# Reassignment of PSUM banks and the matching waits in the pipelined sparse path of a five-layer graph-attention kernel

A Trainium2 kernel in raw Bass, reviewed for correctness before it was run.

## The reference

~~~python
import numpy as np
import jax
import jax.numpy as jnp
def _softmax(x, axis=-1):
    return jax.nn.softmax(x, axis=axis)
def _gelu(x):
    return jax.nn.gelu(x, approximate=True)
def _silu(x):
    return jax.nn.silu(x)
def _sigmoid(x):
    return jax.nn.sigmoid(x)
def _layernorm(x, axis=-1, eps=1e-05):
    m = jnp.mean(x, axis=axis, keepdims=True)
    v = jnp.var(x, axis=axis, keepdims=True)
    return (x - m) / jnp.sqrt(v + eps)
def _scatter_add(tgt, idx, src, axis=0):
    return tgt.at[idx].add(src)
def _segment_sum(src, seg, n):
    return jax.ops.segment_sum(src, seg, n)
kernel_name = 'mk_adj_resnorm_d4_adj_r2_5a3117'
def setup_inputs(seed: int=0):
    np.random.seed(seed)
    _w = jnp.asarray
    def _rec_inputs():
        import jax
        import jax.numpy as jnp
        _gk = jax.random.key(seed)
        x = -0.001547 + 1.001 * jax.random.normal(jax.random.fold_in(_gk, 1), (8192, 64), jnp.float32)
        _a = jax.random.bernoulli(jax.random.fold_in(_gk, 2), 0.000244141, (8192, 8192))
        _a = jnp.logical_or(_a, jnp.swapaxes(_a, -1, -2))
        _a = jnp.logical_or(_a, jnp.eye(8192, dtype=bool))
        adj = _a.astype(jnp.int32)
        return (x, adj)
    x, adj = _rec_inputs()
    def _L0_gnn_setup():
        import jax, jax.numpy as jnp
        import numpy as np
        N = 2048
        C = 64
        GDEP = 2
        HID = 32
        ALPHA = 0.2
        NEG_INF = jnp.float32(-9000000000000000.0)
        def _gat_layer(h, adj_mask, W_l, lw, lb, a):
            Wh = h @ W_l
            L1, L2 = (lw[:C], lw[C:])
            u = Wh @ L1 @ a
            v = Wh @ L2 @ a
            c = lb @ a
            e = jax.nn.leaky_relu(u + v.T + c, negative_slope=ALPHA)
            scores = jnp.where(adj_mask, e, NEG_INF)
            att = jax.nn.softmax(scores, axis=1)
            return jax.nn.elu(att @ Wh)
        key = jax.random.key(seed)
        ks = jax.random.split(key, 8)
        x = jax.random.normal(ks[0], (N, C), jnp.float32)
        adj = jax.random.randint(ks[1], (N, N), 0, 2, jnp.int32)
        W = jax.random.normal(ks[2], (GDEP, C, C), jnp.float32) / np.sqrt(C)
        lin_w = jax.random.normal(ks[3], (GDEP, 2 * C, HID), jnp.float32) / np.sqrt(2 * C)
        lin_b = jnp.zeros((GDEP, HID), jnp.float32)
        attn = jax.random.normal(ks[4], (GDEP, HID, 1), jnp.float32) / np.sqrt(HID)
        mlp_w = jax.random.normal(ks[5], ((GDEP + 1) * C, C), jnp.float32) / np.sqrt((GDEP + 1) * C)
        mlp_b = jnp.zeros((C,), jnp.float32)
        return dict(x=x, adj=adj, W=W, lin_w=lin_w, lin_b=lin_b, attn=attn, mlp_w=mlp_w, mlp_b=mlp_b)
    _L0_gnn_all = _L0_gnn_setup()
    _L0_gnn_in = {k: v for k, v in _L0_gnn_all.items() if k in ('W', 'lin_w', 'lin_b', 'attn', 'mlp_w', 'mlp_b')}
    del _L0_gnn_all
    def _L1_gnn_setup():
        import jax, jax.numpy as jnp
        import numpy as np
        N = 10000
        F = 64
        O = 64
        key = jax.random.key(seed)
        k1, k2, k3 = jax.random.split(key, 3)
        x = jax.random.normal(k1, (N, F), dtype=jnp.float32)
        adj = jax.random.randint(k2, (N, N), 0, 2, dtype=jnp.int32)
        stdv = float(np.sqrt(6.0 / (2 * F + O)))
        weight = jax.random.uniform(k3, (2 * F, O), dtype=jnp.float32, minval=-stdv, maxval=stdv)
        bias = jnp.zeros((O,), dtype=jnp.float32)
        return {'x': x, 'adj': adj, 'weight': weight, 'bias': bias}
    _L1_gnn_all = _L1_gnn_setup()
    _L1_gnn_in = {k: v for k, v in _L1_gnn_all.items() if k in ('weight', 'bias')}
    del _L1_gnn_all
    def _L2_gnn_setup():
        import jax, jax.numpy as jnp
        import numpy as np
        N = 6144
        IN_C = 64
        OUT_C = 64
        NEG_INF = -1000000000.0
        key = jax.random.key(seed)
        k1, k2, k3, k4 = jax.random.split(key, 4)
        x = jax.random.normal(k1, (N, IN_C), dtype=jnp.float32)
        edge_index = jax.random.randint(k2, (N, N), 0, 2, dtype=jnp.int32)
        weight_w = jax.random.normal(k3, (IN_C, OUT_C), dtype=jnp.float32) * (1.0 / np.sqrt(IN_C))
        weight_a = jax.random.normal(k4, (2 * OUT_C, 1), dtype=jnp.float32) * (1.0 / np.sqrt(OUT_C))
        bias = jnp.zeros((OUT_C,), dtype=jnp.float32)
        return {'x': x, 'edge_index': edge_index, 'weight_w': weight_w, 'weight_a': weight_a, 'bias': bias}
    _L2_gnn_all = _L2_gnn_setup()
    _L2_gnn_in = {k: v for k, v in _L2_gnn_all.items() if k in ('weight_w', 'weight_a', 'bias')}
    del _L2_gnn_all
    def _L3_gnn_setup():
        import jax, jax.numpy as jnp
        import numpy as np
        ALPHA = 0.2
        NEG_INF = -9000000000000000.0
        key = jax.random.key(seed)
        k1, k2, k3, k4 = jax.random.split(key, 4)
        N, F_IN, F_OUT = (512, 64, 64)
        h = jax.random.normal(k1, (N, F_IN), dtype=jnp.float32)
        adj = jax.random.randint(k2, (N, N), 0, 2, dtype=jnp.int32)
        lim_W = 1.414 * np.sqrt(6.0 / (F_IN + F_OUT))
        W = jax.random.uniform(k3, (F_IN, F_OUT), minval=-lim_W, maxval=lim_W, dtype=jnp.float32)
        lim_a = 1.414 * np.sqrt(6.0 / (2 * F_OUT + 1))
        a = jax.random.uniform(k4, (2 * F_OUT, 1), minval=-lim_a, maxval=lim_a, dtype=jnp.float32)
        return {'h': h, 'adj': adj, 'W': W, 'a': a}
    _L3_gnn_all = _L3_gnn_setup()
    _L3_gnn_in = {k: v for k, v in _L3_gnn_all.items() if k in ('W', 'a')}
    del _L3_gnn_all
    return {'x': x, 'adj': adj, 'L0_gnn_W': _L0_gnn_in['W'], 'L0_gnn_lin_w': _L0_gnn_in['lin_w'], 'L0_gnn_lin_b': _L0_gnn_in['lin_b'], 'L0_gnn_attn': _L0_gnn_in['attn'], 'L0_gnn_mlp_w': _L0_gnn_in['mlp_w'], 'L0_gnn_mlp_b': _L0_gnn_in['mlp_b'], 'L1_gnn_weight': _L1_gnn_in['weight'], 'L1_gnn_bias': _L1_gnn_in['bias'], 'L2_gnn_weight_w': _L2_gnn_in['weight_w'], 'L2_gnn_weight_a': _L2_gnn_in['weight_a'], 'L2_gnn_bias': _L2_gnn_in['bias'], 'L3_gnn_W': _L3_gnn_in['W'], 'L3_gnn_a': _L3_gnn_in['a']}
def reference(x, adj, L0_gnn_W, L0_gnn_lin_w, L0_gnn_lin_b, L0_gnn_attn, L0_gnn_mlp_w, L0_gnn_mlp_b, L1_gnn_weight, L1_gnn_bias, L2_gnn_weight_w, L2_gnn_weight_a, L2_gnn_bias, L3_gnn_W, L3_gnn_a):
    import jax
    import jax.numpy as jnp
    def _L0_gnn_ref(x, adj, W, lin_w, lin_b, attn, mlp_w, mlp_b):
        import jax, jax.numpy as jnp
        import numpy as np
        N = 2048
        C = 64
        GDEP = 2
        HID = 32
        ALPHA = 0.2
        NEG_INF = jnp.float32(-9000000000000000.0)
        def _gat_layer(h, adj_mask, W_l, lw, lb, a):
            Wh = h @ W_l
            L1, L2 = (lw[:C], lw[C:])
            u = Wh @ L1 @ a
            v = Wh @ L2 @ a
            c = lb @ a
            e = jax.nn.leaky_relu(u + v.T + c, negative_slope=ALPHA)
            scores = jnp.where(adj_mask, e, NEG_INF)
            att = jax.nn.softmax(scores, axis=1)
            return jax.nn.elu(att @ Wh)
        mask = adj > 0
        h = x
        outs = [h]
        for i in range(GDEP):
            h = ALPHA * x + (1.0 - ALPHA) * _gat_layer(h, mask, W[i], lin_w[i], lin_b[i], attn[i])
            outs.append(h)
        ho = jnp.concatenate(outs, axis=-1)
        return ho @ mlp_w + mlp_b
    def _L1_gnn_ref(x, adj, weight, bias):
        import jax, jax.numpy as jnp
        import numpy as np
        N = 10000
        F = 64
        O = 64
        a = (adj == 1).astype(x.dtype)
        deg = jnp.sum(a, axis=1, keepdims=True)
        x1 = a @ x / deg
        n_x = jnp.concatenate([x1, x], axis=1)
        return n_x @ weight + bias
    def _L2_gnn_ref(x, edge_index, weight_w, weight_a, bias):
        import jax, jax.numpy as jnp
        import numpy as np
        N = 6144
        IN_C = 64
        OUT_C = 64
        NEG_INF = -1000000000.0
        wh = x @ weight_w
        a_src = weight_a[:OUT_C, 0]
        a_dst = weight_a[OUT_C:, 0]
        e = (wh @ a_src)[:, None] + (wh @ a_dst)[None, :]
        e = jax.nn.leaky_relu(e, negative_slope=0.01)
        scores = jnp.where(edge_index > 0, e, NEG_INF)
        attention = jax.nn.softmax(scores, axis=1)
        out = attention @ wh
        return out + bias
    def _L3_gnn_ref(h, adj, W, a):
        import jax, jax.numpy as jnp
        import numpy as np
        ALPHA = 0.2
        NEG_INF = -9000000000000000.0
        F_OUT = W.shape[1]
        Wh = h @ W
        a1, a2 = (a[:F_OUT, 0], a[F_OUT:, 0])
        e = (Wh @ a1)[:, None] + (Wh @ a2)[None, :]
        e = jax.nn.leaky_relu(e, negative_slope=ALPHA)
        scores = jnp.where(adj > 0, e, jnp.float32(NEG_INF))
        attention = jax.nn.softmax(scores, axis=1)
        h_prime = attention @ Wh
        return jax.nn.elu(h_prime)
    x = _layernorm(x + _L0_gnn_ref(x, adj, L0_gnn_W, L0_gnn_lin_w, L0_gnn_lin_b, L0_gnn_attn, L0_gnn_mlp_w, L0_gnn_mlp_b), axis=-1)
    x = _layernorm(x + _L1_gnn_ref(x, adj, L1_gnn_weight, L1_gnn_bias), axis=-1)
    x = _layernorm(x + _L2_gnn_ref(x, adj, L2_gnn_weight_w, L2_gnn_weight_a, L2_gnn_bias), axis=-1)
    x = _layernorm(x + _L3_gnn_ref(x, adj, L3_gnn_W, L3_gnn_a), axis=-1)
    return x
_drawn_inputs = setup_inputs
def setup_inputs(seed=0):
    import zlib
    import numpy as np
    out = dict(_drawn_inputs(seed))
    spreads = {'L0_gnn_lin_b': (0.0, 0.8),
     'L0_gnn_mlp_b': (0.0, 0.1),
     'L1_gnn_bias': (0.0, 0.1),
     'L2_gnn_bias': (0.0, 0.1)}
    factors = {}
    for name, (base, spread) in spreads.items():
        noise = np.random.default_rng([zlib.crc32(name.encode()), seed]).standard_normal(out[name].shape)
        drawn = base * np.exp(spread * noise) if base else spread * noise
        out[name] = jnp.asarray(drawn.astype(out[name].dtype))
    for name, factor in factors.items():
        out[name] = (out[name] * factor).astype(out[name].dtype)
    return out
~~~

## The kernel before

This version failed with a data race:

~~~text
PsumBankConflict: PSUM bank conflict (core 0): PE WRITE(ps) and the earlier DVE READ(ps) both use PSUM bank 4, partitions 0-31, and nothing orders them: the earlier instruction is DVE instruction #1422 and engine PE is only synchronized with DVE instructions through #1418. Two engines may not access one 2048-byte PSUM bank within the same 32-partition quadrant at the same time, reads included and whether or not their bytes overlap (here partitions 0-127 on DVE and 0-127 on PE): the bank is one single-ported RAM per partition and the hardware does not arbitrate. On trn2 the NEFF runs to completion and NRT reports TRAINIUM_NC_ERROR_TYPE_PSUM_COLLISION (NRT_EXEC_COMPLETED_WITH_ERR, code 1004), a colliding read can return corrupted data and a colliding Activation or DVE write is mostly dropped; measured for every pairing of a PE write, an Activation read or write and a DVE read or write in one block, clean across quadrants and across banks. Order the two with a semaphore wait, or put them on different banks. (neuron-cc's scheduler fences such pairs, in a pass concourse does not run; Tile serializes the accesses to each PSUM bank.)
Prior Instruction I-14067 : DVE TensorTensor wait:S[epi_step]>=2 out=[dt.float32@arena_set+21142:[[25640, 128], [1, 256]]] in=[dt.float32@arena_set+21142:[[25640, 128], [1, 256]], dt.float32@ps_set+2152:[[4096, 128], [66, 4], [1, 64]]] op=AluOpType.add  update:S[epi_step]++1
[cut]
~~~

Parts that the change does not touch are left out, as marked.

~~~python
from contextlib import ExitStack
import numpy as np
import concourse.bass as bass
from concourse import mybir
F32 = mybir.dt.float32
BF16 = mybir.dt.bfloat16
I32 = mybir.dt.int32
ALU = mybir.AluOpType
ACT = mybir.ActivationFunctionType
AX = mybir.AxisListType.X
P = 128
N = 8192
C = 64
NT = N // P
TC = C + 2
RC = TC + C
UT = 4
NU = NT // UT
NGR = NU
NQ = 4
QC = N // NQ
SLOTS = 16
CH = 5
CAP = CH * P
GW = 1024
GB = N // GW
BIG = 1.0e30
TB = 4
NB = NT // TB
NEG = 9.0e15
EPS = 1e-5
HID = 32
LW = SLOTS + 2
ARENA = 25640
L0_MIX = 0.2
SLOPE = [0.2, 0.2, None, 0.01, 0.2]
NL = len(SLOPE)
MLP2 = NL * RC
WT = MLP2 + C
A2 = WT + 4 * (C + 1)
LT = A2 + 4
AV = LT + 2 * 2 * C
LB = AV + 2
BLOB = LB + 2 * (C + 1)
WT_OF = {0: 0, 1: 1, 3: 2, 4: 3}
# ... lines 46 to 53 left out
def build(nc, x_in, adj_in, blob_in, out):
    adj_t = adj_in.rearrange("(t p) j -> t p j", p=P)
    with ExitStack() as ctx:
        def sb(name, shape, dt):
            return ctx.enter_context(nc.sbuf_tensor(name, shape, dt))
        def sem(name):
            return ctx.enter_context(nc.semaphore(name))
        x = sb("nodes", [P, NT, C], F32)
        res = sb("res", [P, NT, C], F32)
        hid = sb("hid", [P, NT, C], F32)
        tab = sb("tab", [P, NT, TC], F32)
        own = sb("own", [P, NT], F32)
        w = sb("w", [P, BLOB], F32)
# ... lines 67 to 74 left out
        def take(n, dt=F32):
            words = n * (2 if dt == BF16 else 4) // 4
            view = arena[:, Place.at:Place.at + words]
            Place.at += words
            assert Place.at <= ARENA, Place.at
            return view if dt == F32 else view.bitcast(dt)
        vb = take(N)
        s = take(2 * N).rearrange("p (a j) -> p a j", a=2)
# ... lines 83 to 87 left out
        keyb = take(GW)
        keys = take(UT * SLOTS).rearrange("p (k s) -> p k s", k=UT)
        ki, gi = take(UT * SLOTS, I32), take(UT * SLOTS, I32)
        bits = take(GB * UT * SLOTS, I32).rearrange("p (b n) -> p b n", b=GB)
        cand = take(UT * GB * SLOTS).rearrange("p (k b s) -> p k b s", k=UT, b=GB)
        dtmp = take(P, BF16)
        valid = take(UT * SLOTS).rearrange("p (k s) -> p k s", k=UT)
        deg4, end4 = take(UT), take(UT)
        lst = take(UT * LW).rearrange("p (k s) -> p k s", k=UT)
        mtmp = take(CAP)
        mf = take(2 * CAP).rearrange("p (a e) -> p a e", a=2)
        oh = take(UT * CH * SLOTS).rearrange("p (e s) -> p e s", s=SLOTS)
        idx1 = take(UT * CH)
        iota = take(CAP)
# ... lines 102 to 105 left out
        posc = take(CH)
        rs = take(NT * NQ).rearrange("p (t r) -> p t r", r=NQ)
        rsum, tot, bad, base_of, endall, deg, dgb = (take(NT) for _ in range(7))
        badn = take(1)
        dg = take(NT)
        vbias = take(NT * SLOTS).rearrange("p (t s) -> p t s", s=SLOTS)
        idx = take(NT * CH, I32)
        rowi, slot = take(NT * CH), take(NT * CH)
        ixs = take(2 * UT * CH, I32).rearrange("p (a e) -> p a e", a=2)
        feat = take(2 * UT * CH * TC).rearrange("p (a e c) -> p a e c", a=2, c=TC)
        mb = arena[:, 0:UT * CAP]
        st = arena[:, UT * CAP:3 * UT * CAP].rearrange("p (a e i) -> p a e i", a=2, i=P)
        q = take(UT * CH * SLOTS).rearrange("p (e s) -> p e s", s=SLOTS)
        vs = take(UT * SLOTS).rearrange("p (k s) -> p k s", k=UT)
        vself, vmax, zr, zs, ws = (take(UT) for _ in range(5))
        um = take(2 * UT).rearrange("p (k a) -> p k a", a=2)
        we = take(UT * CH)
        rd = take(UT)
        part = take(UT * C).rearrange("p (k c) -> p k c", c=C)
        flag = sb("flag", [P, 1], I32)
        stage = take(2 * UT * C).rearrange("p (b k c) -> p b k c", b=2, c=C)
        eb, sq = (take(UT * C).rearrange("p (k c) -> p k c", c=C) for _ in range(2))
        mean, var, yr, yt = (take(UT) for _ in range(4))
        yi = take(UT, I32)
        UE, AG = UT * SLOTS, UT * SLOTS + 2 * UT * CH
        ps = ctx.enter_context(nc.psum_tensor("ps", [P, 8, 512], F32))
        tables = [nc.dram_tensor(f"table{k}", (N, TC), F32, kind="Internal").ap() for k in range(2)]
        x_loaded = sem("x_loaded")
        w_loaded = sem("w_loaded")
        const_made = sem("const_made")
        vec_const = sem("vec_const")
        w_mm = sem("w_mm")
        w_cp = sem("w_cp")
        staged = sem("staged")
        t_turned = sem("t_turned")
        xt_copied = sem("xt_copied")
        proj_done = sem("proj_done")
        proj_used = sem("proj_used")
        nodes_ready = sem("nodes_ready")
        diag_made = sem("diag_made")
        vb_summed = sem("vb_summed")
        vb_ready = sem("vb_ready")
        adj_loaded = [sem(f"adj_loaded{r}") for r in range(NQ)]
        conv_loaded = [sem(f"conv_loaded{r}") for r in range(NQ)]
        sparse_const = sem("sparse_const")
        converted = sem("converted")
        diag_cut = sem("diag_cut")
        folded = sem("folded")
        code_used = sem("code_used")
# ... lines 155 to 177 left out
        mt_turned = sem("mt_turned")
        mb_copied = sem("mb_copied")
        epi_step = sem("epi_step")
        self_in = sem("self_in")
# ... lines 182 to 185 left out
        sum_mm = sem("sum_mm")
        sum_used = sem("sum_used")
        adj_used = sem("adj_used")
        z_ready = sem("z_ready")
# ... lines 190 to 201 left out
        GATS = [l for l in range(NL) if SLOPE[l] is not None]
        ELUS = [0, 1, 4]
        LAYER_OF = {0: 0, 1: 1, 2: None, 3: 2, 4: 3, 5: 4}
        AFTER = {0: [1], 1: [2, 3], 2: [4], 3: [5], 4: [6]}
        def gats_before(l):
            return sum(k < l for k in GATS)
        def unit_no(n, g):
            return {0: g, 1: g + NGR, 2: g * 2 + 2 * NGR, 3: g * 2 + (2 * NGR + 1)}[n] if n < 4 else g + n * NGR
        def buffer_of(n, b):
            return n - 2 if n in (2, 3) else b
        def elu_no(l, g):
            return g + ELUS.index(l) * NGR
        def group_of(tensor, g):
            return tensor[:, bass.ds(g * UT, UT), :]
        @block.sync
        def _(sp):
# ... lines 218 to 240 left out
            with sp.If(dense):
                for l in range(NL):
                    def load(t, first):
                        for h in range(NQ):
# ... lines 245 to 253 left out
            with sp.Else():
# ... lines 255 to 257 left out
                with sp.Fori(0, NGR) as g:
                    store_result(g)
                sp.wait_ge(table_stored, NL * NGR * 16)
            sp.wait_ge(out_stored, NGR * 16)
        @block.gpsimd
# ... lines 263 to 314 left out
        def _(pe):
            pe.wait_ge(w_loaded, 16)
            pe.wait_ge(const_made, 5)
            for l in range(2):
                for k in range(2):
                    mm = pe.matmul(ps[0:C, 0, 2 * l + k:2 * l + k + 1], w[0:HID, LT + (2 * l + k) * C:LT + (2 * l + k + 1) * C],
                                   w[0:HID, AV + l:AV + l + 1], start=True, stop=True)
            mm.then_inc(w_mm, 1)
            pe.wait_ge(w_cp, 1)
            for l in GATS:
                o = ps[0:C + 1, 1 + WT_OF[l], 0:2]
                rhs = a2[:, l, :] if l < 2 else w[0:C, A2 + 2 * (l - 3):A2 + 2 * (l - 2)]
                lhs = w[0:C, WT + WT_OF[l] * (C + 1):WT + (WT_OF[l] + 1) * (C + 1)]
                mm = pe.matmul(o, lhs, rhs, start=True, stop=(l >= 2))
                if l < 2:
                    mm = pe.matmul(ps[0:C + 1, 1 + WT_OF[l], 1:2], w[0:HID, LB + l * (C + 1):LB + (l + 1) * (C + 1)],
                                   w[0:HID, AV + l:AV + l + 1], start=False, stop=True)
            mm.then_inc(w_mm, 1)
            pe.wait_ge(w_cp, 2)
            def turn(n, g, b):
                u = unit_no(n, g)
                pe.wait_ge(staged, u + 1)
                if not (isinstance(u, int) and u == 0):
                    pe.wait_ge(xt_copied, u)
                for k in range(UT):
                    mm = pe.matmul(ps[0:C, 7, k * P:(k + 1) * P], stage[:, buffer_of(n, b), k, :], ident[:, :],
                                   start=True, stop=True)
                mm.then_inc(t_turned, 1)
            def product(n, g, b):
                u = unit_no(n, g)
                pe.wait_ge(xt_copied, u + 1)
                if not (isinstance(u, int) and u == 0):
                    pe.wait_ge(proj_used, u)
                l = LAYER_OF[n]
                rhs, cols = (w[0:C + 1, MLP2:MLP2 + C], C) if l is None else (w[0:C + 1, l * RC:(l + 1) * RC], RC)
                for k in range(UT):
                    mm = pe.matmul(ps[:, 2 + k // 2, (k % 2) * RC:(k % 2) * RC + cols],
                                   xt[:, buffer_of(n, b), k * P:(k + 1) * P], rhs, start=True, stop=True)
                mm.then_inc(proj_done, 1)
            def spread(l):
                base = gats_before(l) * NU
# ... lines 356 to 366 left out
            def aggregate(l):
                if SLOPE[l] is not None:
                    spread(l)
                def tile(t, b, first):
                    if SLOPE[l] is None:
                        pe.wait_ge(m_ready, t + 1)
                    else:
                        pe.wait_ge(p_ready, t + (gats_before(l) * NT + 1))
                    tb = t * NB + l * NT * NB
                    def turned(g):
                        if not (first and g < 2):
                            pe.wait_ge(pt_copied, tb + (g - 1))
                        for k in range(TB):
                            j = g * TB + k
                            mm = pe.transpose(ps[:, g % 2, k * P:(k + 1) * P], s[:, b, j * P:(j + 1) * P], ident[:, :])
                        mm.then_inc(p_turned, 1)
                    def summed(g):
                        pe.wait_ge(pt_copied, tb + (g + 1))
                        for k in range(TB):
                            j = g * TB + k
                            mm = pe.matmul(ps[:, 2 + b, 0:TC], pt[:, g % 2, k * P:(k + 1) * P], tab[:, j, :],
                                           start=(j == 0), stop=(j == NT - 1))
                        mm.then_inc(pt_used, 1)
                    turned(0)
                    if not (l == 0 and isinstance(t, int) and t < 2):
                        pe.wait_ge(agg_used, t + (l * NT - 1))
                    for g in range(NB):
# ... lines 394 to 401 left out
            def fold(t, b, first):
                pe.wait_ge(diag_cut, t + 1)
                if not first:
                    pe.wait_ge(code_used, t)
                for k in range(GB):
                    for h in range(2):
                        mm = pe.matmul(ps[:, h, :], sid[:, k, :], ab[:, b, k * GW + h * 512:k * GW + (h + 1) * 512],
                                       start=(k == 0), stop=(k == GB - 1))
                mm.then_inc(folded, 1)
            def lists(g, first):
                pe.wait_ge(deg_ready, g + 1)
                if not first:
                    pe.wait_ge(lists_ready, g)
                pe.matmul(ps[:, 4, 0:UT], below, deg4, start=True, stop=True).then_inc(base_mm, 1)
                for k in range(UT):
                    pe.wait_ge(mf_ready, g * UT + (k + 1))
                    for c in range(CH):
                        mm = pe.matmul(ps[:, 5, (k * CH + c) * LW:(k * CH + c + 1) * LW],
                                       mf[:, k % 2, c * P:(c + 1) * P], lst[:, k, :], start=True, stop=True)
                    mm.then_inc(list_mm, 1)
            def build_group(g, first, last):
                for k in range(UT):
                    if not (last and k == UT - 1):
                        fold(g * UT + (k + 1), (k + 1) % 2, False)
                lists(g, first)
            def sparse(l):
                gat = SLOPE[l] is not None
                banks = [6] if l == 0 else [6, 0]
                def turned_rows(g, b):
                    pe.wait_ge(st_ready, g + (l * NGR + 1))
                    for c in range(CH):
                        m = g * CH + (gats_before(l) * NGR * CH + c)
                        if not (isinstance(m, int) and m < 2):
                            pe.wait_ge(mb_copied, m + (1 - len(banks)) if l > 0 else m)
                        elif m == 1 and l == 0:
                            pe.wait_ge(mb_copied, 1)
                        for k in range(UT):
                            mm = pe.transpose(ps[:, banks[c % len(banks)], k * P:(k + 1) * P],
                                              st[:, b, c * UT + k, :], ident[:, :])
                        mm.then_inc(mt_turned, 1)
                def turn_of(g, i, b, first, last):
                    if gat:
                        gn = g + (gats_before(l) * NGR + 1)
                        pe.wait_ge(q_ready, gn)
                        for k in range(UT):
                            for c in range(CH):
                                e = k * CH + c
                                mm = pe.matmul(ps[:, 4, k * SLOTS:(k + 1) * SLOTS], st[:, b, e, :], q[:, e, :],
                                               start=(c == 0), stop=(c == CH - 1))
                        mm.then_inc(vp_mm, 1)
                        pe.wait_ge(mb_copied, g * CH + (gats_before(l) * NGR + 1) * CH)
                        pe.wait_ge(um_ready, gn)
                        for e in range(UT * CH):
                            mm = pe.matmul(ps[:, 4, UE + e * 2:UE + (e + 1) * 2], mb[:, e * P:(e + 1) * P], um[:, e // CH, :],
                                           start=True, stop=True)
                        mm.then_inc(um_mm, 1)
                    if not first and l < NL - 1:
                        turn(AFTER[l][0], g - 1, 1 - b)
                        product(AFTER[l][0], g - 1, 1 - b)
                    if gat:
                        pe.wait_ge(fs_ready, gn)
                    else:
                        pe.wait_ge(st_ready, g + (l * NGR + 1))
                        pe.wait_ge(gathered[b], i * (16 * UT * CH) + (l * (NGR // 2) + 1) * 16 * UT * CH)
                        if not first:
                            pe.wait_ge(sum_used, g + l * NGR)
                    for k in range(UT):
                        for c in range(CH):
                            e = k * CH + c
                            mm = pe.matmul(ps[:, 4, AG + k * TC:AG + (k + 1) * TC], st[:, b, e, :], feat[:, b, e, :],
                                           start=(c == 0), stop=(c == CH - 1))
                    mm.then_inc(sum_mm, 1)
                    if gat and not last:
                        turned_rows(g + 1, 1 - b)
                    if l == 1 and not first:
                        turn(3, g - 1, 1 - b)
                        product(3, g - 1, 1 - b)
                if gat:
                    turned_rows(0, 0)
                turn_of(0, 0, 0, True, False)
                turn_of(1, 0, 1, False, False)
                with pe.Fori(1, NGR // 2 - 1) as i:
                    for b in range(2):
                        turn_of(2 * i + b, i, b, False, False)
                for b in range(2):
                    turn_of(NGR - 2 + b, NGR // 2 - 1, b, False, b == 1)
                if l < NL - 1:
                    for n in AFTER[l]:
                        turn(n, NGR - 1, 1)
                        product(n, NGR - 1, 1)
            turn(0, 0, 0)
            product(0, 0, 0)
            turn(0, 1, 1)
            product(0, 1, 1)
# ... lines 496 to 508 left out
            dense = pe.value_load(flag[0:1, 0:1])
            for l in range(NL):
                with pe.If(dense):
                    aggregate(l)
                    if l < NL - 1:
                        with pe.Fori(0, NGR // 2) as i:
                            for b in range(2):
                                for n in AFTER[l]:
                                    turn(n, 2 * i + b, b)
                                    product(n, 2 * i + b, b)
                    else:
                        pe.nop()
                with pe.Else():
                    sparse(l)
        @block.scalar
        def _(act):
            def put(n, g, b):
                u = unit_no(n, g)
                if n > 0:
                    act.wait_ge(nodes_ready, u + (1 - NGR))
                if not (isinstance(u, int) and u < 2):
                    act.wait_ge(t_turned, u - 1)
                act.activation(stage[:, buffer_of(n, b), :, :], group_of(hid if n in (1, 2) else x, g), ACT.Copy).then_inc(staged, 1)
            def take_turned(n, g, b):
                u = unit_no(n, g)
                act.wait_ge(t_turned, u + 1)
                if not (isinstance(u, int) and u < 2):
                    act.wait_ge(proj_done, u - 1)
                act.activation(xt[0:C, buffer_of(n, b), :], ps[0:C, 7, :], ACT.Copy).then_inc(xt_copied, 1)
# ... lines 538 to 540 left out
            def aggregate(l):
# ... lines 542 to 554 left out
                def tile(t, b, first):
# ... lines 556 to 559 left out
                    for g in range(NB):
                        act.wait_ge(p_turned, tb + (g + 1))
                        if not (first and g < 2):
                            act.wait_ge(pt_used, tb + (g - 1))
                        act.activation(pt[:, g % 2, :], ps[:, g % 2, :], ACT.Copy).then_inc(pt_copied, 1)
                if gat:
                    scores(0, 0, True)
                    scores(1, 1, True)
                tile(0, 0, l == 0)
                if gat:
                    scores(2, 0, False)
                tile(1, 1, False)
                with act.Fori(1, NT // 2 - 1) as i:
                    for b in range(2):
                        if gat:
                            scores(2 * i + (b + 1), 1 - b, False)
                        tile(2 * i + b, b, False)
                if gat:
                    scores(NT - 1, 1, False)
                tile(NT - 2, 0, False)
                tile(NT - 1, 1, False)
            def convert(t, b, first):
                for r in range(NQ):
                    act.wait_ge(conv_loaded[r], t * 16 + 16)
                    if r == 0 and not first:
                        act.wait_ge(folded, t - 1)
                    act.activation(ab[:, b, r * QC:(r + 1) * QC], adjq[:, r, :], ACT.Copy,
                                   accum_out=rs[:, bass.ds(t, 1), r]).then_inc(converted, 1)
            def sparse(l):
                gat = SLOPE[l] is not None
                gb = gats_before(l) * NGR
                banks = [6] if l == 0 else [6, 0]
                def copy_rows(g):
                    for c in range(CH):
                        act.wait_ge(mt_turned, g * CH + (gb * CH + c + 1))
                        act.activation(mb[:, c * UT * P:(c + 1) * UT * P], ps[:, banks[c % len(banks)], :],
                                       ACT.Copy).then_inc(mb_copied, 1)
                def turn_of(g, b, first, last):
                    if l in ELUS and not first:
                        elu_exp_of(l, g - 1)
                    if not first and l < NL - 1:
                        put(AFTER[l][0], g - 1, 1 - b)
                        take_turned(AFTER[l][0], g - 1, 1 - b)
                    if gat:
                        act.wait_ge(self_in, g + (gb + 1))
                        act.activation(ws, ws, ACT.Exp).then_inc(self_exp, 1)
                        act.wait_ge(edge_in, g + (gb + 1))
                        act.activation(we, we, ACT.Exp).then_inc(edge_exp, 1)
                    if l == 1 and not first:
                        put(3, g - 1, 1 - b)
                    if gat and not last:
                        copy_rows(g + 1)
                    if l == 1 and not first:
                        take_turned(3, g - 1, 1 - b)
                if gat:
                    copy_rows(0)
# ... lines 616 to 620 left out
                for b in range(2):
                    turn_of(NGR - 2 + b, b, False, b == 1)
                if l in ELUS:
                    elu_exp_of(l, NGR - 1)
                if l < NL - 1:
                    for n in AFTER[l]:
                        put(n, NGR - 1, 1)
# ... lines 628 to 647 left out
            dense = act.value_load(flag[0:1, 0:1])
            for l in range(NL):
                with act.If(dense):
                    aggregate(l)
                    with act.Fori(0, NGR // 2) as i:
                        for b in range(2):
                            if l in ELUS:
                                elu_exp_of(l, 2 * i + b)
                            if l < NL - 1:
                                for n in AFTER[l]:
                                    put(n, 2 * i + b, b)
                                    take_turned(n, 2 * i + b, b)
                            elif l not in ELUS:
                                act.nop()
                with act.Else():
                    sparse(l)
        @block.vector
        def _(dve):
# ... lines 666 to 676 left out
            def blink(ins):
                link(ins, build_count)
            def slink(ins):
                link(ins, sparse_count)
            def elink(ins):
# ... lines 682 to 688 left out
            for l in GATS:
                cp = dve.tensor_copy(w[0:C + 1, l * RC + C:l * RC + TC], ps[0:C + 1, 1 + WT_OF[l], 0:2])
            cp.then_inc(w_cp, 1)
            dve.wait_ge(const_made, 5)
            def take_products(n, g, stored=False):
                l = LAYER_OF[n]
                if stored and l > 0:
                    dve.wait_ge(table_stored, 16 * NGR * l)
                dve.wait_ge(proj_done, unit_no(n, g) + 1)
                halves = [group_of(v, g).rearrange("p (a k) c -> p a k c", k=2) for v in (res, x, tab)]
                both = ps[:, 2:4, 0:2 * RC].rearrange("p a (k c) -> p a k c", k=2)
                if l is None:
                    dve.tensor_tensor(halves[0], both[:, :, :, 0:C], halves[0], ALU.add).then_inc(proj_used, 1)
                    dve.wait_ge(proj_used, unit_no(n, g) + 1)
                    return
                dve.tensor_tensor(halves[0], both[:, :, :, TC:RC], halves[0 if n == 1 else 1], ALU.add)
                dve.tensor_copy(halves[2][:, :, :, 0:C + 1], both[:, :, :, 0:C + 1])
                dve.tensor_copy(own[:, bass.ds(g * UT, UT)].rearrange("p (a k) -> p a k", k=2),
# ... lines 707 to 774 left out
            BUILD = UT * (1 + 3) + 17
# ... lines 776 to 791 left out
            def build_lists(g):
# ... lines 793 to 828 left out
                for k in range(UT):
                    if k > 0:
                        dve.wait_ge(mf_ready, g * UT + k)
                    blink(dve.tensor_scalar(mtmp, iota, lst[:, k, SLOTS:SLOTS + 1], None, ALU.is_ge))
                    if k >= 2:
                        dve.wait_ge(list_mm, g * UT + (k - 1))
# ... lines 835 to 837 left out
                rows = ps[:, 5, 0:UT * CH * LW].rearrange("p (e s) -> p e s", s=LW)
                dve.tensor_scalar(rowi[:, ne], rows[:, :, SLOTS + 1], -1.0, None, ALU.add)
                blink(dve.tensor_tensor(slot[:, ne].rearrange("p (k c) -> p k c", k=UT),
                                        posc.unsqueeze(1).to_broadcast([P, UT, CH]),
                                        rows[:, :, SLOTS].rearrange("p (k c) -> p k c", k=UT), ALU.subtract))
                all3 = [P, UT * CH, SLOTS]
                blink(dve.tensor_tensor(oh, iota[:, 0:SLOTS].unsqueeze(1).to_broadcast(all3),
                                        slot[:, ne].unsqueeze(2).to_broadcast(all3), ALU.is_equal))
                blink(dve.tensor_tensor(oh, oh, rows[:, :, 0:SLOTS], ALU.mult))
                blink(dve.tensor_reduce(idx1, oh, AX, ALU.add))
                blink(dve.tensor_scalar(idx1, idx1, 1.0, float(N), ALU.max, ALU.min))
# ... lines 849 to 861 left out
            def build_group(g, last):
                build_count.start(1 + g * BUILD, 0, BUILD - 1) if last else build_count.start(1, g, BUILD)
                for k in range(UT):
                    if not (last and k == UT - 1):
                        cut_diagonal(g * UT + (k + 1), (k + 1) % 2)
                    code_keys(g * UT + k, k)
# ... lines 868 to 887 left out
            LN_LINKS = 8 + 12
            POST = {0: 2, 1: 2 + LN_LINKS, 2: 1 + LN_LINKS, 3: 1 + LN_LINKS, 4: 2 + LN_LINKS}
            def post_base(l):
                return sum(POST[k] for k in range(l)) * NGR
            def post_first(l, g):
                post_count.start(post_base(l), g, POST[l])
                h = group_of(hid, g)
                if l in ELUS:
                    dve.wait_ge(elu_exp, elu_no(l, g) + 1)
                    plink(dve.scalar_tensor_tensor(out=h, in0=h, scalar=0.0, in1=eb, op0=ALU.max, op1=ALU.add))
# ... lines 898 to 902 left out
                if l == 4:
                    plink(dve.scalar_tensor_tensor(out=group_of(res, g), in0=h, scalar=-1.0, in1=group_of(res, g),
                                                   op0=ALU.add, op1=ALU.add))
                else:
                    plink(dve.tensor_tensor(group_of(res, g), h, group_of(res, g), ALU.add))
                normed(g)
# ... lines 909 to 912 left out
            def sparse(l):
                gat = SLOPE[l] is not None
                gb = gats_before(l) * NGR
                f_of = lambda b: feat[:, b, :, :]
                def prep(g, b):
                    for e in range(UT * CH):
                        o = dve.tensor_scalar(st[:, b, e, :], iota[:, 0:P], rowi[:, bass.ds(g * UT * CH + e, 1)], None,
                                              ALU.is_equal)
                    o.then_inc(st_ready, 1)
                    if gat:
                        all3 = [P, UT * CH, SLOTS]
                        dve.tensor_tensor(q, iota[:, 0:SLOTS].unsqueeze(1).to_broadcast(all3),
                                          slot[:, bass.ds(g * UT * CH, UT * CH)].unsqueeze(2).to_broadcast(all3),
                                          ALU.is_equal).then_inc(q_made, 1)
                def edge_scores(g, i, b):
                    dve.wait_ge(q_made, g + (gb + 1))
                    dve.wait_ge(gathered[b], i * (16 * UT * CH) + (l * (NGR // 2) + 1) * 16 * UT * CH)
                    all3 = [P, UT * CH, SLOTS]
                    dve.tensor_tensor(q, q, f_of(b)[:, :, C:C + 1].to_broadcast(all3), ALU.mult).then_inc(q_ready, 1)
                def row_max(g):
                    n = bass.ds(g * UT, UT)
                    vown, u = tab[:, n, C], own[:, n]
                    dve.tensor_tensor(vself, vown, dgb[:, n], ALU.add)
                    dve.wait_ge(vp_mm, g + (gb + 1))
                    slink(dve.tensor_tensor(vs, ps[:, 4, 0:UE].rearrange("p (k s) -> p k s", k=UT), vbias[:, n, :], ALU.add))
                    slink(dve.tensor_reduce(vmax, vs, AX, ALU.max))
                    slink(dve.tensor_tensor(vmax, vmax, vself, ALU.max))
                    slink(dve.tensor_tensor(zr, u, vmax, ALU.add))
                    dve.scalar_tensor_tensor(out=um[:, :, 1], in0=zr, scalar=SLOPE[l], in1=zr, op0=ALU.mult, op1=ALU.max)
                    dve.tensor_copy(um[:, :, 0], u).then_inc(um_ready, 1)
                def self_scores(g):
                    n = bass.ds(g * UT, UT)
                    slink(dve.tensor_tensor(zs, own[:, n], tab[:, n, C], ALU.add))
                    slink(dve.scalar_tensor_tensor(out=zs, in0=zs, scalar=SLOPE[l], in1=zs, op0=ALU.mult, op1=ALU.max))
                    slink(dve.tensor_tensor(zs, zs, um[:, :, 1], ALU.subtract))
                    dve.tensor_scalar(ws, zs, 0.0, None, ALU.min).then_inc(self_in, 1)
                def edge_inputs(g, b):
                    ue = ps[:, 4, UE:AG].rearrange("p (e a) -> p e a", a=2)
                    dve.wait_ge(um_mm, g + (gb + 1))
                    slink(dve.tensor_tensor(we, ue[:, :, 0], f_of(b)[:, :, C], ALU.add))
                    slink(dve.scalar_tensor_tensor(out=we, in0=we, scalar=SLOPE[l], in1=we, op0=ALU.mult, op1=ALU.max))
                    slink(dve.tensor_tensor(we, we, ue[:, :, 1], ALU.subtract))
                    dve.tensor_scalar(we, we, 0.0, None, ALU.min).then_inc(edge_in, 1)
                def scaled(g, b):
                    n = bass.ds(g * UT, UT)
                    dve.wait_ge(edge_exp, g + (gb + 1))
                    f = f_of(b)
                    dve.tensor_tensor(f, f, we.unsqueeze(2).to_broadcast([P, UT * CH, TC]), ALU.mult).then_inc(fs_ready, 1)
                    slink(dve.tensor_tensor(ws, ws, dg[:, n], ALU.mult))
                def summed(g):
                    epi_count.start(l * NGR * 3 + sum(k < l for k in ELUS) * NGR, g, 3 + (l in ELUS))
                    n = bass.ds(g * UT, UT)
                    wself = ws if gat else dg[:, n]
                    dve.tensor_tensor(part, tab[:, n, 0:C], wself.unsqueeze(2).to_broadcast([P, UT, C]), ALU.mult)
                    dve.wait_ge(sum_mm, g + (l * NGR + 1))
                    sums = ps[:, 4, AG:AG + UT * TC].rearrange("p (k c) -> p k c", k=UT)
                    elink(dve.tensor_tensor(rd, sums[:, :, C + 1], wself, ALU.add))
                    elink(dve.reciprocal(rd, rd))
                    elink(dve.tensor_tensor(part, part, sums[:, :, 0:C], ALU.add))
                    o = dve.tensor_tensor(group_of(hid, g), part, rd.unsqueeze(2).to_broadcast([P, UT, C]), ALU.mult)
                    if l in ELUS:
                        elink(o)
                        elu_input(l, g)
                    else:
                        o.then_inc(sum_used, 1)
                        dve.wait_ge(sum_used, sum_base + g + 1)
                sum_base = sum(k < l for k in range(NL) if k not in ELUS) * NGR
                def turn_of(g, i, b, first, last):
                    sparse_count.start(gats_before(l) * NGR * 11, g, 11 if gat else 0)
                    if gat:
                        edge_scores(g, i, b)
                    if not first:
                        summed(g - 1)
                    if gat:
                        row_max(g)
                    if not first:
                        post_first(l, g - 1)
                    if gat:
                        self_scores(g)
                        edge_inputs(g, b)
# ... lines 993 to 996 left out
                    if not last:
                        prep(g + 1, 1 - b)
                    if not first and l < NL - 1:
                        take_products(AFTER[l][-1], g - 1, True)
                prep(0, 0)
# ... lines 1002 to 1010 left out
                post_second(l, NGR - 1)
                if l < NL - 1:
                    take_products(AFTER[l][-1], NGR - 1, True)
            dve.wait_ge(x_loaded, 16)
# ... lines 1015 to 1025 left out
            dense = dve.value_load(flag[0:1, 0:1])
            for l in range(NL):
                with dve.If(dense):
                    aggregate(l)
                    with dve.Fori(0, NGR) as g:
                        if l in ELUS:
                            elu_input(l, g)
                        post_first(l, g)
                        post_second(l, g)
                        if l < NL - 1:
                            take_products(AFTER[l][-1], g)
                with dve.Else():
                    sparse(l)
def packed(i):
# ... lines 1040 to 1043 left out
    bias = [f["L0_gnn_mlp_b"], None, f["L1_gnn_bias"], f["L2_gnn_bias"], None]
    for l in range(NL):
        blob[:C, l * RC:l * RC + C] = tables[l]
        if rest[l] is not None:
            blob[:C, l * RC + TC:(l + 1) * RC] = rest[l]
        if bias[l] is not None:
            blob[C, l * RC + TC:(l + 1) * RC] = bias[l]
        if l in WT_OF:
            blob[:C, WT + WT_OF[l] * (C + 1):WT + WT_OF[l] * (C + 1) + C] = tables[l].T
# ... lines 1053 to 1062 left out
def kernel(x, adj, **weights):
# ... lines 1064 to 1071 left out
    args = [nc.dram_tensor(n, a.shape, mybir.dt.from_np(a.dtype), kind="ExternalInput").ap() for n, a in arrays.items()]
    out = nc.dram_tensor("result", (N, C), F32, kind="ExternalOutput").ap()
# ... lines 1074 to 1076 left out
~~~

## The change

The sparse path overlaps TensorE work for group g+1 with VectorE work that is still finishing group g. The change gives each kind of PSUM result its own bank: slot values in bank 4, per-edge row terms in bank 5, weighted sums in bank 6, and transposed one-hot rows alternating between banks 0 and 1 in every attention layer. The transpose wait becomes the uniform two-buffer form `mb_copied >= m - 1`. In the layer without attention, the wait on `sum_used` now uses the base that VectorE uses when it counts that semaphore.

~~~diff
--- before.py
+++ after.py
@@ -126,9 +126,8 @@
         stage = take(2 * UT * C).rearrange("p (b k c) -> p b k c", b=2, c=C)
         eb, sq = (take(UT * C).rearrange("p (k c) -> p k c", c=C) for _ in range(2))
         mean, var, yr, yt = (take(UT) for _ in range(4))
         yi = take(UT, I32)
-        UE, AG = UT * SLOTS, UT * SLOTS + 2 * UT * CH
         ps = ctx.enter_context(nc.psum_tensor("ps", [P, 8, 512], F32))
         tables = [nc.dram_tensor(f"table{k}", (N, TC), F32, kind="Internal").ap() for k in range(2)]
         x_loaded = sem("x_loaded")
         w_loaded = sem("w_loaded")
@@ -425,17 +424,15 @@
                         fold(g * UT + (k + 1), (k + 1) % 2, False)
                 lists(g, first)
             def sparse(l):
                 gat = SLOPE[l] is not None
-                banks = [6] if l == 0 else [6, 0]
+                banks = [0, 1]
                 def turned_rows(g, b):
                     pe.wait_ge(st_ready, g + (l * NGR + 1))
                     for c in range(CH):
                         m = g * CH + (gats_before(l) * NGR * CH + c)
                         if not (isinstance(m, int) and m < 2):
-                            pe.wait_ge(mb_copied, m + (1 - len(banks)) if l > 0 else m)
-                        elif m == 1 and l == 0:
-                            pe.wait_ge(mb_copied, 1)
+                            pe.wait_ge(mb_copied, m - 1)
                         for k in range(UT):
                             mm = pe.transpose(ps[:, banks[c % len(banks)], k * P:(k + 1) * P],
                                               st[:, b, c * UT + k, :], ident[:, :])
                         mm.then_inc(mt_turned, 1)
@@ -451,9 +448,9 @@
                         mm.then_inc(vp_mm, 1)
                         pe.wait_ge(mb_copied, g * CH + (gats_before(l) * NGR + 1) * CH)
                         pe.wait_ge(um_ready, gn)
                         for e in range(UT * CH):
-                            mm = pe.matmul(ps[:, 4, UE + e * 2:UE + (e + 1) * 2], mb[:, e * P:(e + 1) * P], um[:, e // CH, :],
+                            mm = pe.matmul(ps[:, 5, e * 2:(e + 1) * 2], mb[:, e * P:(e + 1) * P], um[:, e // CH, :],
                                            start=True, stop=True)
                         mm.then_inc(um_mm, 1)
                     if not first and l < NL - 1:
                         turn(AFTER[l][0], g - 1, 1 - b)
@@ -463,13 +460,13 @@
                     else:
                         pe.wait_ge(st_ready, g + (l * NGR + 1))
                         pe.wait_ge(gathered[b], i * (16 * UT * CH) + (l * (NGR // 2) + 1) * 16 * UT * CH)
                         if not first:
-                            pe.wait_ge(sum_used, g + l * NGR)
+                            pe.wait_ge(sum_used, g + sum(k < l for k in range(NL) if k not in ELUS) * NGR)
                     for k in range(UT):
                         for c in range(CH):
                             e = k * CH + c
-                            mm = pe.matmul(ps[:, 4, AG + k * TC:AG + (k + 1) * TC], st[:, b, e, :], feat[:, b, e, :],
+                            mm = pe.matmul(ps[:, 6, k * TC:(k + 1) * TC], st[:, b, e, :], feat[:, b, e, :],
                                            start=(c == 0), stop=(c == CH - 1))
                     mm.then_inc(sum_mm, 1)
                     if gat and not last:
                         turned_rows(g + 1, 1 - b)
@@ -587,9 +584,9 @@
                                    accum_out=rs[:, bass.ds(t, 1), r]).then_inc(converted, 1)
             def sparse(l):
                 gat = SLOPE[l] is not None
                 gb = gats_before(l) * NGR
-                banks = [6] if l == 0 else [6, 0]
+                banks = [0, 1]
                 def copy_rows(g):
                     for c in range(CH):
                         act.wait_ge(mt_turned, g * CH + (gb * CH + c + 1))
                         act.activation(mb[:, c * UT * P:(c + 1) * UT * P], ps[:, banks[c % len(banks)], :],
@@ -933,9 +930,9 @@
                     n = bass.ds(g * UT, UT)
                     vown, u = tab[:, n, C], own[:, n]
                     dve.tensor_tensor(vself, vown, dgb[:, n], ALU.add)
                     dve.wait_ge(vp_mm, g + (gb + 1))
-                    slink(dve.tensor_tensor(vs, ps[:, 4, 0:UE].rearrange("p (k s) -> p k s", k=UT), vbias[:, n, :], ALU.add))
+                    slink(dve.tensor_tensor(vs, ps[:, 4, 0:UT * SLOTS].rearrange("p (k s) -> p k s", k=UT), vbias[:, n, :], ALU.add))
                     slink(dve.tensor_reduce(vmax, vs, AX, ALU.max))
                     slink(dve.tensor_tensor(vmax, vmax, vself, ALU.max))
                     slink(dve.tensor_tensor(zr, u, vmax, ALU.add))
                     dve.scalar_tensor_tensor(out=um[:, :, 1], in0=zr, scalar=SLOPE[l], in1=zr, op0=ALU.mult, op1=ALU.max)
@@ -946,9 +943,9 @@
                     slink(dve.scalar_tensor_tensor(out=zs, in0=zs, scalar=SLOPE[l], in1=zs, op0=ALU.mult, op1=ALU.max))
                     slink(dve.tensor_tensor(zs, zs, um[:, :, 1], ALU.subtract))
                     dve.tensor_scalar(ws, zs, 0.0, None, ALU.min).then_inc(self_in, 1)
                 def edge_inputs(g, b):
-                    ue = ps[:, 4, UE:AG].rearrange("p (e a) -> p e a", a=2)
+                    ue = ps[:, 5, 0:2 * UT * CH].rearrange("p (e a) -> p e a", a=2)
                     dve.wait_ge(um_mm, g + (gb + 1))
                     slink(dve.tensor_tensor(we, ue[:, :, 0], f_of(b)[:, :, C], ALU.add))
                     slink(dve.scalar_tensor_tensor(out=we, in0=we, scalar=SLOPE[l], in1=we, op0=ALU.mult, op1=ALU.max))
                     slink(dve.tensor_tensor(we, we, ue[:, :, 1], ALU.subtract))
@@ -964,9 +961,9 @@
                     n = bass.ds(g * UT, UT)
                     wself = ws if gat else dg[:, n]
                     dve.tensor_tensor(part, tab[:, n, 0:C], wself.unsqueeze(2).to_broadcast([P, UT, C]), ALU.mult)
                     dve.wait_ge(sum_mm, g + (l * NGR + 1))
-                    sums = ps[:, 4, AG:AG + UT * TC].rearrange("p (k c) -> p k c", k=UT)
+                    sums = ps[:, 6, 0:UT * TC].rearrange("p (k c) -> p k c", k=UT)
                     elink(dve.tensor_tensor(rd, sums[:, :, C + 1], wself, ALU.add))
                     elink(dve.reciprocal(rd, rd))
                     elink(dve.tensor_tensor(part, part, sums[:, :, 0:C], ALU.add))
                     o = dve.tensor_tensor(group_of(hid, g), part, rd.unsqueeze(2).to_broadcast([P, UT, C]), ALU.mult)
~~~

## The check

The check is the build for the chip, then a run in the instruction-level simulator with its race detector on. The run must end, and the outputs must be finite and agree with the reference within bounds. The ways it can end:

A. it passes
B. a data race: two accesses to the same memory (SBUF, PSUM or DRAM) that nothing orders, a PSUM bank conflict among them
C. a semaphore race: a wait that different increments can meet, or an increment or clear that is not ordered with a wait and can change what the wait sees
D. deadlock or hang: instructions wait on each other for ever, whether the build finds the cycle, the simulator stops, or the run times out
E. NaN or inf turns up in an output or on the way
F. wrong values: finite, but they differ from the reference by more than the check allows
G. a read of memory that was never written or still holds another tile's data, or an access out of bounds
H. the build refuses the kernel: no space, an operand or instruction that the hardware rules do not allow, or a check of the builder such as low-precision accumulation
I. the chip stops the program with an error

## The review, before the run

**The old conflict.** VectorE instruction 1422 is the third link of `summed(0)`, reading the sums in bank 4. TensorE had been released by `q_ready` from `edge_scores(1)` (1418) and was writing group 1's slot values into bank 4. The Trainium skill's PSUM page says two engines on one bank and quadrant collide even at disjoint columns, so moving columns could not help. The sums now sit in bank 6.

**Bank 4 (slot values).** The write for g+1 waits for `q_ready`, incremented by `edge_scores(g+1)`. The only read is in `row_max(g)`, earlier in VectorE order. The list-building read of bank 4 is earlier still. Safe.

**Bank 5 (edge terms).** The write for g+1 waits for `um_ready` from `row_max(g+1)`. Both reads are in `edge_inputs(g)`, before it. The build's list results in bank 5 are read before the first `um_ready`. 40 columns fit.

**Bank 6 (sums).** 4*66 = 264 columns fit. In attention layers the write waits for `fs_ready` from `scaled(g+1)`, which follows `summed(g)`. In layer 2 the first group waits for `st_ready >= 33`. That comes from `prep(0, 0)` of layer 2, after layer 1's last `summed`. Later groups wait for `sum_used`.

**`sum_used` count.** Only layers outside `ELUS`, which are 2 and 3, increment it. The old wait `g + l * NGR` asked for 33 at g=1 of layer 2, when only 1 had been counted; it would have hung. The new base is 0 for layer 2, so g=1 waits for 1, supplied by `summed(0)` in the same VectorE turn. VectorE's own `sum_base` uses the same formula (0, then 16 for layer 3).

**Banks 0 and 1 (the place deserving most suspicion).** CH is 5, so the bank order is 0,1,0,1,0 and the next group starts at 0 again. For m=5 the local wait is `mb_copied >= 4`, which does not cover copy 4 in the same bank. The wait before the edge matmuls, `pe.wait_ge(mb_copied, g * CH + (gats_before(l) * NGR + 1) * CH)`, already required 5 before `turned_rows(1, 1)`. Within a group, m waits until copy m-2 is done, which is the right bank.

Across layers, m=80 needs 79 and TensorE has already seen 80; m=160 likewise. At m=0 and 1 the earlier users are the `fold` matmuls. Their reader appears to be VectorE's `code_keys`, ordered before `prep(0, 0)` and therefore before `st_ready`. ScalarE uses the same `banks = [0, 1]`.

**`mb`.** ScalarE overwrites it only after `mt_turned` of g+1, which TensorE issues after the edge matmuls of g. Safe.

**`st`, `q`, `um`.** `prep(g+1, 1-b)` follows the `sum_mm` wait for g-1. `q` is rewritten after the `vp_mm` wait, `um` after the `um_mm` wait. Safe.

**Banks 2, 3 and 7.** Unchanged. `proj_used >= u` and `xt_copied >= u` guard them. Units 2g+32 and 2g+33 alternate in layer 1, and TensorE, ScalarE and VectorE visit them in the same order.

**Cycles.** In layer 1, ScalarE does `put(3)`, `copy_rows(g+1)`, `take_turned(3)`. TensorE does `turned_rows(g+1)`, then `turn(3)`. `prep(g+1)` does not wait for product 3. No cycle was found, whichever of `scaled` and `post_second` comes first in the hidden lines.

**Link counts.** `slink` is used 4+3+3+1 = 11 times per group, matching the base. `elink` is 3, or 4 with ELU, also matching.

**Accumulation and numerics.** Each accumulation group in banks 4 and 6 finishes before the next `start` in that bank. Padding edges have a zero one-hot row and a score clamped at 0 before the exponential, so they stay finite. The formulas match the reference.

**Leftover names.** No visible use of `UE` or `AG` remains.

**Least trust.** The earlier run stopped in layer 0 as group 1 began, so later groups and layers have no evidence from it. The gather, table-store and normalisation code is hidden.

A 0.68, B 0.11, C 0.03, D 0.06, E 0.02, F 0.06, G 0.02, H 0.01, I 0.01

Forecast: A.

## The result

The version passed the check.

## Why

The failing run of the version before decides the first point. Its read starts at `ps_set+2152`. Bank 4 starts at 4*512 = 2048, and the old `AG` was 64 + 40 = 104, so the read is the weighted sums. The instruction waits for `epi_step` at 2, which fits the third chained operation of `summed(0)` in layer 0. Counting back from #1422, past the reciprocal, the `rd` add and the `part` multiply, gives #1418, the last instruction of `edge_scores(1)`. That instruction increments `q_ready` and lets TensorE start the slot matmuls of group 1 in bank 4. The sums now sit in `ps[:, 6, ...]`, so these two no longer meet.

What orders each bank in the new version:

- **Bank 4.** `pe.wait_ge(q_ready, gn)` releases the write for group g+1. VectorE increments it after the read in `row_max(g)`.
- **Bank 5.** `pe.wait_ge(um_ready, gn)` releases the write. `row_max(g+1)` follows both reads in `edge_inputs(g)`. Edge terms left in bank 4 would share it with the slot values, so each read and write would need checking against both kinds.
- **Bank 6, attention layers.** `pe.wait_ge(fs_ready, gn)` orders the write after `scaled(g)`, and `summed(g - 1)` comes before that in the VectorE turn.
- **Bank 6, layer 2.** For g = 0 the `st_ready` wait is 33. The 33rd increment comes from `prep(0, 0)` of layer 2, after the whole of layer 1. For g = 1 the `sum_used` wait is 1, which `summed(0)` supplies. The old form asked for 1 + 2*16 = 33, while layer 2 can raise the semaphore to 16 at most. By count that would have hung; it was not run, because the earlier version stopped first.
- **Banks 0 and 1.** Within a group, `pe.wait_ge(mb_copied, m - 1)` means copy m-2, the previous user of the same bank, is done. Since `CH` is 5, the order 0,1,0,1,0 restarts at 0, and for m = 5 the wait of 4 does not cover copy 4. The wait before the edge matmuls, `pe.wait_ge(mb_copied, g * CH + (gats_before(l) * NGR + 1) * CH)`, is 5 at g = 0 and precedes `turned_rows(1, 1)` on TensorE. The `fs_ready` wait before `turned_rows(1, 1)` gives the same order a second way, since `scaled(0)` waits for `edge_exp`, which ScalarE raises after `copy_rows(0)`.
- **Both sides of the transposes.** TensorE and ScalarE each set `banks = [0, 1]` and index by `c`. Changing one side only would have made ScalarE copy banks that hold other data.

The remaining banks keep one use each in this path: 2 and 3 for products, 7 for `turn`.

The pass confirms these orders together on the inputs of the check. It does not show which waits are needed one by one. The failing read belongs to `sparse`, so that run took the `Else` branch, and nothing shows the dense branch running. The code left out, including the gathers, `normed`, `code_keys` and the tail of `sparse`, is supported by the pass and not by reading.

## On a chip

The Trainium skill's page "ScalarE: Activation LUTs" says that `Exp` is a table approximation, measured up to 165 units in the last place off for inputs in [1, 2), and nothing shown says whether the simulator evaluates the same table. Speed on a chip is also open, since no timing is shown.

## The review in hindsight

The forecast was right. The step that decided it was the group boundary in banks 0 and 1. The review saw that "For m=5 the local wait is `mb_copied >= 4`, which does not cover copy 4 in the same bank", and then found the earlier wait of 5 on the same engine. A reading that stopped at the local wait would have forecast a bank conflict. The second deciding step was counting `sum_used` from its increments, 33 asked for against 1 supplied, and finding that the new base agrees with VectorE's `sum_base`.

One sentence claims more than the listing supports: "The formulas match the reference." Part of `packed`, `normed` and other arithmetic are left out, so that could be checked only for the visible operations. The review also named instruction 1422 without showing the offset, 2152 - 2048 = 104, that identifies it.

## What to carry to other kernels

When work is pipelined across two engines, list for each PSUM bank every writer and reader and the semaphore that orders each neighbouring pair; the Trainium skill's page "PSUM — Partial Sum Buffer" says that disjoint columns of one bank and quadrant still collide, and the earlier run shows that conflict. When an odd number of steps alternates over two buffers, check the restart at the group boundary separately, because the wait that serves inside a group can be one short there. When only some layers increment a semaphore, compute the base of each wait from those layers alone.
